# A change to a kernel

A Trainium2 kernel in Tile. Each change is traced through the code before it is run; then its result is given, and at the end why.

## The inputs

From the reference program:

~~~python
kernel_name = 'mk_macaron_d4_jaxref_r8_ad53f2'
~~~

The reference program's inputs, by name, type and shape:

~~~text
L0_attn_input_data: float32 [1, 2048, 128]
L0_attn_qk: float32 [128, 128]
L0_attn_ov: float32 [128, 128]
L0_ffn_W: float32 [128, 128]
L0_ffn_b: float32 [128]
L0_ffn_V_r: float32 [128, 32]
L0_ffn_C: float32 [128, 32]
L1_attn_a: float32 [32, 64]
L1_attn_b: float32 [32, 64]
L1_attn_c: float32 [32, 64]
L1_ffn_w12: float32 [8, 512, 128]
L1_ffn_w3: float32 [8, 128, 256]
L1_ffn_gate_w: float32 [8, 128]
L2_attn_Wq: float32 [128, 128]
L2_attn_bq: float32 [128]
L2_attn_Wk: float32 [128, 128]
L2_attn_bk: float32 [128]
L2_attn_Wv: float32 [128, 128]
L2_attn_bv: float32 [128]
L2_attn_Wo: float32 [128, 128]
L2_attn_bo: float32 [128]
L2_ffn_w_gate: int32 [384, 128]
L2_ffn_w_up: int32 [384, 128]
L2_ffn_w_down: int32 [128, 384]
L3_attn_Wq: float32 [128, 128]
L3_attn_bq: float32 [128]
L3_attn_Wk: float32 [128, 128]
L3_attn_bk: float32 [128]
L3_attn_Wv: float32 [128, 128]
L3_attn_bv: float32 [128]
L3_attn_Wo: float32 [128, 128]
L3_attn_bo: float32 [128]
L3_ffn_q_w: float32 [128, 128]
L3_ffn_k_w: float32 [128, 128]
L3_ffn_v_w: float32 [128, 128]
L3_ffn_out_w: float32 [128, 128]
L3_ffn_gate_w: float32 [128, 128]
L3_ffn_gate_b: float32 [128]
L3_ffn_scale_w: float32 [16, 8]
L3_ffn_n1_g: float32 [128]
L3_ffn_n1_b: float32 [128]
L3_ffn_n2_g: float32 [128]
L3_ffn_n2_b: float32 [128]
L3_ffn_moe_gate_w: float32 [128, 8]
L3_ffn_moe_gate_b: float32 [8]
L3_ffn_w1: float32 [8, 128, 256]
L3_ffn_b1: float32 [8, 256]
L3_ffn_ln_g: float32 [8, 256]
L3_ffn_ln_b: float32 [8, 256]
L3_ffn_w2: float32 [8, 256, 128]
L3_ffn_b2: float32 [8, 128]
L3_ffn_res_scale: float32 [8]
~~~

## The kernel

This version passes the check below. Parts that the changes do not touch are left out, as marked.

~~~python
import math
from contextlib import ExitStack
import numpy as np
import concourse.bass as bass
import concourse.tile as tile
from concourse import mybir
from concourse._compat import with_exitstack
from concourse.masks import make_identity
F32 = mybir.dt.float32
F32R = mybir.dt.float32r
I32 = mybir.dt.int32
U32 = mybir.dt.uint32
AF = mybir.ActivationFunctionType
ALU = mybir.AluOpType
AX = mybir.AxisListType
PSUM = bass.MemoryType.PSUM
DRAM = bass.MemoryType.DRAM
P = 128
S = 2048
D = 128
NT = S // P
CW = 512
NC = S // CW
TC = CW // P
E = 8
NH = 16
HD = 8
NG = 4
NEG = -1.0e30
NK = 32
KD = 64
NP = NK // 2
NK_SCAN = 4
XT = (S - 1) // P
WTN = 516
@with_exitstack
def tile_macaron(ctx: ExitStack, tc: tile.TileContext, a: dict, out: bass.AP):
# ... lines 38 to 45 left out
        src = a[name] if src is None else src
# ... lines 47 to 56 left out
    order = {"pinned": False, "mode": "free"}
    def pin(ins):
        if order["pinned"]:
# ... lines 60 to 65 stand in the diff
    make_identity(nc, ident)
    anti = const.tile([P, P], F32, name="anti")
# ... lines 68 to 87 left out
    nc.gpsimd.iota(iota_i, pattern=[[1, E]], base=0, channel_multiplier=0)
    iota = const.tile([P, E], F32, name="iota")
# ... lines 90 to 92 left out
    before = const.tile([P, P], F32, name="before")
# ... lines 94 to 99 left out
    nc.gpsimd.iota(iota_pi, pattern=[[1, P]], base=0, channel_multiplier=0)
    iota_p = const.tile([P, P], F32, name="iota_p")
    nc.vector.tensor_copy(iota_p, iota_pi)
    iota_x = iota_p[:, 0 : E + XT]
    token_i = const.tile([P, NT], I32, name="token_i")
    nc.gpsimd.iota(token_i, pattern=[[P, NT]], base=0, channel_multiplier=1)
# ... lines 106 to 108 left out
    nc.gpsimd.iota(pidx_i, pattern=[[0, 1]], base=0, channel_multiplier=1)
    pidx = const.tile([P, 1], F32, name="pidx")
    nc.vector.tensor_copy(pidx, pidx_i)
    nc.vector.tensor_single_scalar(pidx_i, pidx_i, E - 1, op=ALU.bitwise_and)
    pidx8 = const.tile([P, 1], F32, name="pidx8")
    nc.vector.tensor_copy(pidx8, pidx_i)
    kr_in = []
    for n in ("shift", "aT", "bT", "cT"):
        kr_in.append(const.tile(list(a[n].shape), F32, name=n))
        loads[len(kr_in) % 2].dma_start(out=kr_in[-1], in_=a[n])
    x = const.tile([P, NT, D], F32, name="x")
    for c in range(NC):
        loads[c % 2].dma_start(
            out=x[:, c * TC : (c + 1) * TC, :],
            in_=a["x"][c * CW : (c + 1) * CW, :].rearrange("(t p) d -> p t d", p=P),
# ... lines 124 to 159 stand in the diff
        return v[:, c * TC : (c + 1) * TC, :]
    def layernorm_chunk(src, dst, c):
        norm(tiles_of(src, c), tiles_of(dst, c))
    def layernorm(src, dst):
# ... lines 164 to 177 left out
    def bias_to_x(c, row):
        xs = x[:, c * TC : (c + 1) * TC, :]
# ... lines 180 to 186 stand in the diff
            for t in range(TC):
                i = c * TC + t
                mm(ps[:, t, :], lhsT[:, i * P : (i + 1) * P], weight)
            add_to_x(c, ps, scale)
    def top2(pool, logits):
        NT = logits.shape[1]
# ... lines 193 to 196 left out
        def wide(v):
            return v.unsqueeze(2).to_broadcast([P, NT, E])
        idx = iota.unsqueeze(1).to_broadcast([P, NT, E])
# ... lines 200 to 222 stand in the diff
            _, xnT = normed(psum)
            for c in range(NC):
                bias_to_x(c, w["l0_b"])
            project_to_x(psum, xnT, w["weff"], 0.5)
    def l0_weights(pool):
# ... lines 228 to 230 left out
        with tc.tile_pool(name="l0w_ps", bufs=1, space=PSUM) as psum:
# ... lines 232 to 237 left out
        scale = 1.0 / math.sqrt(D)
# ... lines 239 to 260 left out
                pr = sb.tile([P, S], F32, tag="pr", name="pr")
# ... lines 262 to 266 left out
                    sc = ps_s.tile([P, half], F32, tag="sc", name="sc")
# ... lines 268 to 297 left out
                po = ps_1.tile([P, D], F32, tag="po", name="po")
# ... lines 299 to 333 left out
            A = mats.tile([P, NP, KD], F32, tag="A", name="A")
# ... lines 335 to 369 left out
                    A2 = mats.tile([P, NP, KD], F32, tag="A", name="A")
# ... lines 371 to 452 left out
            sb1 = es.enter_context(tc.tile_pool(name="m1", bufs=1))
# ... lines 454 to 459 left out
            logits = sb1.tile([P, NT, E], F32, name="logits")
# ... lines 461 to 479 left out
                    po = psum.tile([P, TC, D], F32, tag="po", name="po")
# ... lines 481 to 499 left out
    def ring(name, tag="w", shape=(P, CW), bufs=10):
        return pools["ring"].tile(list(shape), F32, tag=tag, name=name, bufs=bufs)
    def wide_tile(name):
        return ring(name, "pr", (P, WTN), 11)
    def banks(name):
        return pools["sc"].tile([P, 2, CW], F32, tag="sc", name=name)
    def bank(name):
        if order["mode"] == "drain":
            return banks(name)[:, 0, :]
        return pools["tp"].tile([P, CW], F32, tag="tp", name=name)
    def out_bank(name):
# ... lines 511 to 517 stand in the diff
            evac(dst, src)
    def queue():
        turn["q"] += 1
        return nc.scalar if order["mode"] in ("free", "fill") and turn["q"] % 2 else nc.sync
    def chain(tasks):
        for task in tasks:
# ... lines 524 to 526 left out
        for task in tasks:
            for _ in task:
                pass
    def four(ps):
        return ps.rearrange("p (t d) -> p t d", d=D)
    def normed_chunk(c, xn, xnT):
        norm(tiles_of(x, c), xn, on_act=order["mode"] != "drain")
        yield 2
        ps = bank("xn_tp")
# ... lines 536 to 539 left out
    def l2_chunk(c, w):
        HB = 3
        xn = ring("xn_t", "xn_t", (P, TC, D), 2)
        xc = ring("xc")
        yield from normed_chunk(c, xn, xc)
        hid = []
        for hb in range(HB):
            ps = banks("gu")
            mm(ps[:, 0, :], w["l2_wgT"][:, hb * P : (hb + 1) * P], xc)
            mm(ps[:, 1, :], w["l2_wuT"][:, hb * P : (hb + 1) * P], xc)
            h = ring("hid")
            if order["mode"] == "free":
                nc.scalar.activation(h, ps[:, 0, :], AF.Silu, scale=1.0)
# ... lines 553 to 561 stand in the diff
        for t in range(TC):
            for hb in range(HB):
                mm(po[:, t * P : (t + 1) * P], hid[hb][:, t * P : (t + 1) * P], w["l2_wdT"][:, hb, :],
                   start=hb == 0, stop=hb == HB - 1)
        add_to_x(c, four(po), 0.5)
        yield 1
    class Heads:
        causal = False
# ... lines 570 to 575 stand in the diff
            yield from self.project(which, c, hi.bitcast(F32R), lo.bitcast(F32R))
            parts = (hi, lo, lo, hi) if which == "q" else (hi, lo)
            d = (dq if which == "q" else dk)[c]
            for n, part in enumerate(parts):
                queue().dma_start(out=d[:, n * HD : (n + 1) * HD, :], in_=part)
            if which == "q":
# ... lines 582 to 598 stand in the diff
            yield from self.send("k", c)
            if c == 0:
                yield from self.send("q", 0)
        def value(self, c):
# ... lines 603 to 607 left out
            dst = va_flat[:, c * TC : (c + 1) * TC, 0 : NH * (HD + 1)].rearrange(
                "p t (h r) -> p t h r", r=HD + 1
            )[:, :, :, 0:HD]
            self.put_values(dst, ps.rearrange("p (t h d) -> p t h d", t=TC, d=HD))
            self.valued.add(c)
            yield 1
        def query(self, c):
# ... lines 615 to 635 stand in the diff
            self.xnT[c] = ring("xnT", "xnT", (P, CW), 4)
            yield from normed_chunk(c, xn, self.xnT[c])
        def project(self, which, c, hi, lo):
            tables = list(self.tables(c))
            cols = self.wp[self.pre + "_bcol"]
            n = 0 if which == "q" else 2
            ps = banks("pj")
            for k, half in enumerate("AB"):
# ... lines 644 to 660 stand in the diff
        def finish(self, c, ctxT):
            ps = bank("proj")
            for t in range(TC):
                mm(ps[:, t * P : (t + 1) * P], ctxT[:, t * P : (t + 1) * P], self.wp[self.pre + "_o"])
            add_to_x(c, four(ps), 1.0)
            yield 1
    class GatedHeads(Heads):
# ... lines 668 to 672 left out
        def normed(self, c):
            self.rows[c] = ring("rows", "rows", (P, TC, D), 4)
            self.xnT[c] = ring("xnT", "xnT", (P, CW), 4)
            yield from normed_chunk(c, self.rows[c], self.xnT[c])
        def project(self, which, c, hi, lo):
# ... lines 678 to 684 stand in the diff
                yield 1
                ps = bank("sg_ps")
# ... lines 687 to 694 stand in the diff
        def put_values(self, dst, ps):
            put(dst, ps)
        def finish(self, c, ctxT):
            w = self.w
            ps = bank("g_ps")
# ... lines 700 to 725 stand in the diff
                nc.sync.dma_start(
                    out=qp[j * KD : j * KD + KR + 2, :, :].bitcast(F32),
# ... lines 728 to 761 stand in the diff
                transpose(
                    pt[:, t * P : (t + 1) * P], mt[:, t, :, :].rearrange("p s h -> p (s h)")
                )
            mT = small.tile([8, CW], F32R, tag="h_mT", name="h_mT")
            nc.scalar.copy(mT, pt)
            for s in range(4):
                r = (s % 2) * KD + KR
                nc.sync.dma_start(
                    out=qp[r : r + 2, s // 2, :].bitcast(F32), in_=mT[2 * s : 2 * s + 2, :].bitcast(F32)
                )
        outs = {}
        weighted = {}
        def weight(u, kb, p):
            qc, g = u
            qp, _ = queries[u]
            diag = causal and kb >= qc * TC
            off = (kb - qc * TC) * P if diag else 0
            tiles = []
            for j in range(2):
                sc = pools["tp"].tile([P, CW], F32, tag="tp", name="st")
                r = slice(j * KD, (j + 1) * KD)
                mm(sc[:, off:], kp[r, 2 * g + p, kb * P : (kb + 1) * P], qp[r, p, off:])
# ... lines 784 to 790 stand in the diff
                nc.scalar.activation(pr[:, off:CW], sc[:, off:], AF.Exp, scale=A.scale)
                weighted.setdefault((u, kb), []).append(pr)
        def accumulate(u, kb, part):
            qc, g = u
            nkb = (qc + 1) * TC if causal else NT
            off = (kb - qc * TC) * P if causal and kb >= qc * TC else 0
            lo, hi = max(off, part * CW // 2), (part + 1) * CW // 2
# ... lines 798 to 810 left out
        def close(u):
            qc, g = u
# ... lines 813 to 818 left out
            for t in range(TC):
# ... lines 820 to 827 stand in the diff
            if g == NG - 1:
                yield 1
                ctx_c = contexts.pop(qc)
# ... lines 831 to 833 left out
                ctxT = ring("ctxT")
                nc.scalar.copy(ctxT, ps)
# ... lines 836 to 851 stand in the diff
        last = None
# ... lines 853 to 875 stand in the diff
                if w:
                    weight(*w, p)
                if s:
                    score(*s, p)
# ... lines 880 to 906 stand in the diff
        A.current = False
        left = [task for _, task in sorted(waiting, key=lambda e: e[0])]
        for c in range(followed, NC):
            left += follow(c)
# ... lines 911 to 917 left out
    def bc(row, n):
        return row.unsqueeze(1).to_broadcast([P, n, row.shape[1]])
    def col(v, n=E):
        return v.unsqueeze(2).to_broadcast([P, v.shape[1], n])
    class Experts:
        F = 256
        FB = F // P
        NX = E + XT
# ... lines 926 to 928 left out
        def small_tile(self, shape, name, dtype=F32):
            return pools["x1"].tile(list(shape), dtype, tag=name, name=name)
        def begin(self):
            self.rank = self.small_tile([P, NT], "rank")
            self.chosen = self.small_tile([P, NT], "chosen")
# ... lines 934 to 940 stand in the diff
            w, sb = self.w, pools["x2"]
            rank, chosen, oh, rw, count = self.rank, self.chosen, self.oh, self.rw, self.count
# ... lines 943 to 950 stand in the diff
            )
            ps = bank("xx_tp")
            for t in range(TC):
                transpose(ps[:, t * P : (t + 1) * P], xc[:, t, :])
            xT = ring("xT")
            put(xT, ps)
            yield 1
            pl = bank("pl")[:, 0 : TC * E].rearrange("p (t e) -> p t e", e=E)
# ... lines 959 to 999 stand in the diff
            first_wts = []
            for s in range(E):
                first_wts.append(wide_tile("wt"))
                nc.sync.dma_start(out=first_wts[s], in_=a["b3_wt"][s * P : (s + 1) * P, :])
            finish_all(carried)
            for c in range(NC):
                bias_to_x(c, w["b3_n2b"])
            F, FB, NX = self.F, self.FB, self.NX
            rank, chosen, oh, count = self.rank, self.chosen, self.oh, self.count
# ... lines 1009 to 1067 stand in the diff
            def turned(b):
                s0, n = groups[b]
                sel = ring("sel", "ctx_c", (P, TC, D), 2)[0 : 2 * E, :, :].bitcast(F32R)
# ... lines 1071 to 1093 left out
            def first_product(b):
                s0, n = groups[b]
                g = made[b]
                mv = sb.tile([P, TC, 2], F32, tag="mv", name="mv", bufs=2)
                ps = banks("ph")
                ph = [ps[:, k // 2, k % 2 * F : (k % 2 + 1) * F] for k in range(n)]
                for k in range(n):
# ... lines 1101 to 1113 stand in the diff
                s0, n = groups[b]
                g = made[b]
                g["hT"] = [ring("hT") for _ in range(FB)]
                pts = [bank("h_tp") for _ in range(FB)]
# ... lines 1118 to 1127 left out
            def second_product(b):
                s0, n = groups[b]
                g = made.pop(b)
                po = out_bank("po")
                for k in range(n):
                    out_k = po[:, k * P : (k + 1) * P]
                    mm(out_k, g["sel"][:, k, :], b_2, stop=False)
                    for fb in range(FB):
# ... lines 1136 to 1142 stand in the diff
                )
            order["pinned"] = True
            turned(0)
            first_product(0)
            for b in range(len(groups)):
# ... lines 1148 to 1151 left out
                if more:
# ... lines 1153 to 1175 stand in the diff
            return [chain([tail(NC - 1), *after(NC - 1)])]
    def l3_weights(pool):
# ... lines 1178 to 1185 left out
        with tc.tile_pool(name="b3bias", bufs=1) as tmp:
# ... lines 1187 to 1196 left out
    og = dram.tile([(E + XT) * P, D], F32, name="og")
    rest = dram.tile([KD, CW], F32, name="rest")
    dk = [dram.tile([NH, 2 * HD, CW], F32, name=f"dk{c}") for c in range(NC)]
# ... lines 1200 to 1209 left out
        kp = pool.tile([P, NH // 2, S], F32R, name="kp")
# ... lines 1211 to 1246 left out
    kp, va_flat, qps = head_buffers(heads)
    pools["ring"] = ctx.enter_context(tc.tile_pool(name="ring", bufs=1))
    pools["x1"] = ctx.enter_context(tc.tile_pool(name="x1", bufs=1))
    pools["x2"] = ctx.enter_context(tc.tile_pool(name="x2", bufs=1))
    pools["tp"] = ctx.enter_context(tc.tile_pool(name="tp_ps", bufs=3, space=PSUM))
    pools["sc"] = ctx.enter_context(tc.tile_pool(name="sc_ps", bufs=2, space=PSUM))
    pools["av"] = ctx.enter_context(tc.tile_pool(name="av_ps", bufs=1, space=PSUM))
# ... lines 1254 to 1258 left out
    rope2, rope3 = RopeHeads("l2", w2, False), RopeHeads("l3", w3, True)
    gated = [GatedHeads(w3) for _ in range(2)]
    experts = [Experts(w3, g) for g in gated]
# ... lines 1262 to 1271 stand in the diff
    w = np.asarray(w)
    return w.reshape(*w.shape[:-1], NH, HD)[..., order].reshape(w.shape)
# ... lines 1274 to 1283 left out
    same = list(range(HD))
# ... lines 1285 to 1311 left out
    for pre, nm, t, oa, ob in (
        ("l2", "L2_attn", False, same, swap), ("l3", "L3_attn", True, odd_a, odd_b),
    ):
# ... lines 1315 to 1340 left out
        ], axis=2).reshape(E * P, WTN),
# ... lines 1342 to 1357 left out
~~~

## The check

Each version is built for the chip and then run in the instruction-level simulator with its race detector on. The run must end, and the outputs must be finite and agree with the reference within bounds. A version can fail by a data race, a semaphore race, a deadlock, NaN or inf, wrong values, a read of memory that it has not written, or a refusal by the build. The simulator fills memory that was never written with NaN and refuses most reads of bytes that still belong to an earlier tile. Tile gives a tile its slot at its first write; tiles of one tag take their slots in the order in which the code first writes them, while other ready work may be reordered; a deadlock over slots is found when the kernel is built. The race detector takes semaphore waits and drains, with what follows from them, as order. Queue order serves between TensorE's matmuls and transposes, except in the row-tile case below; on another engine it does not order a compute instruction's write after an earlier compute instruction's read, whatever the distance. It also counts as data races, when nothing orders them, two engines on one PSUM bank and 32-partition quadrant, reads included; two matmuls from different row tiles of one tiling mode into one bank and quadrant; and two Pool instructions in which different Q7 cores both read or both write the same 16 partitions, the cores being counted from each operand's start partition. A wait on an engine's compute instruction covers its earlier compute instructions. Most reads of SBUF or PSUM bytes last written under another tensor's name are refused, padding included.

## Change 1, to the kernel above

~~~diff
--- before.py
+++ after.py
@@ -60,6 +60,16 @@
             tc.keep_in_program_order(ins)
     def mm(dst, lhsT, rhs, start=True, stop=True):
         pin(nc.tensor.matmul(dst, lhsT=lhsT, rhs=rhs, start=start, stop=stop))
+    class Ordered:
+        def __getattr__(self, name):
+            method = getattr(nc.vector, name)
+            def call(*args, **kw):
+                ins = method(*args, **kw)
+                if order["mode"] in ("core", "drain"):
+                    tc.keep_in_program_order(ins)
+                return ins
+            return call
+    vec = Ordered()
     def transpose(dst, src):
         pin(nc.tensor.transpose(dst, src, ident))
     ident = const.tile([P, P], F32, name="ident")
@@ -124,36 +134,36 @@
         )
     def inv_sqrt(pool, var, shape, tag):
         v = pool.tile(shape, F32, tag=tag + "_v", name=tag + "_v")
-        nc.vector.tensor_scalar_add(v, var, 1e-5)
+        vec.tensor_scalar_add(v, var, 1e-5)
         g = pool.tile(shape, I32, tag=tag + "_g", name=tag + "_g")
-        nc.vector.tensor_single_scalar(g, v.bitcast(I32), 1, op=ALU.logical_shift_right)
-        nc.vector.tensor_scalar(g, g, -1.0, float(0x5F3759DF), ALU.mult, ALU.add)
+        vec.tensor_single_scalar(g, v.bitcast(I32), 1, op=ALU.logical_shift_right)
+        vec.tensor_scalar(g, g, -1.0, float(0x5F3759DF), ALU.mult, ALU.add)
         r = pool.tile(shape, F32, tag=tag + "_r", name=tag + "_r")
         prev = g.bitcast(F32)
         for _ in range(3):
             h = pool.tile(shape, F32, tag=tag + "_h", name=tag + "_h")
-            nc.vector.tensor_tensor(h, prev, prev, ALU.mult)
-            nc.vector.scalar_tensor_tensor(h, h, -0.5, v, ALU.mult, ALU.mult)
-            nc.vector.scalar_tensor_tensor(r, h, 1.5, prev, ALU.add, ALU.mult)
+            vec.tensor_tensor(h, prev, prev, ALU.mult)
+            vec.scalar_tensor_tensor(h, h, -0.5, v, ALU.mult, ALU.mult)
+            vec.scalar_tensor_tensor(r, h, 1.5, prev, ALU.add, ALU.mult)
             prev = r
         return r
     def norm(src, dst, on_act=False):
         stats = small.tile([P, TC, 6], F32, tag="ln_stats", name="ln_stats")
         mv = small.tile([P, TC, 2], F32, tag="ln_mv", name="ln_mv")
         for t in range(TC):
-            nc.vector.bn_stats(stats[:, t, :], src[:, t, :])
-            nc.vector.bn_aggr(mv[:, t, :], stats[:, t, :])
+            vec.bn_stats(stats[:, t, :], src[:, t, :])
+            vec.bn_aggr(mv[:, t, :], stats[:, t, :])
         rstd = inv_sqrt(small, mv[:, :, 1], [P, TC], "ln")
         if on_act:
             nb = small.tile([P, TC], F32, tag="ln_nb", name="ln_nb")
-            nc.vector.scalar_tensor_tensor(nb, mv[:, :, 0], -1.0, rstd, ALU.mult, ALU.mult)
+            vec.scalar_tensor_tensor(nb, mv[:, :, 0], -1.0, rstd, ALU.mult, ALU.mult)
         for t in range(TC):
             if on_act:
                 nc.scalar.activation(
                     dst[:, t, :], src[:, t, :], AF.Identity, bias=nb[:, t : t + 1], scale=rstd[:, t : t + 1]
                 )
             else:
-                nc.vector.tensor_scalar(
+                vec.tensor_scalar(
                     dst[:, t, :], src[:, t, :], mv[:, t, 0:1], rstd[:, t : t + 1], ALU.subtract, ALU.mult
                 )
     def tiles_of(v, c):
@@ -180,7 +190,7 @@
         nc.gpsimd.tensor_tensor(xs, xs, row.unsqueeze(1).to_broadcast([P, TC, D]), ALU.add)
     def add_to_x(c, ps, scale):
         xs = x[:, c * TC : (c + 1) * TC, :]
-        nc.vector.scalar_tensor_tensor(xs, ps, scale, xs, ALU.mult, ALU.add)
+        vec.scalar_tensor_tensor(xs, ps, scale, xs, ALU.mult, ALU.add)
     def project_to_x(psum, lhsT, weight, scale):
         for c in range(NC):
             ps = psum.tile([P, TC, D], F32, tag="tp", name="proj")
@@ -200,23 +210,23 @@
         idx8 = iota8.unsqueeze(1).to_broadcast([P, NT, E])
         def first_max(values, n):
             m, i, oh, w = t2("m" + n), t2("i" + n), t3("oh" + n), t3("w")
-            nc.vector.tensor_reduce(m, values, AX.X, ALU.max)
-            nc.vector.tensor_tensor(w, values, wide(m), ALU.is_equal)
-            nc.vector.scalar_tensor_tensor(w, w, -float(E), idx8, ALU.mult, ALU.add)
-            nc.vector.tensor_reduce(i, w, AX.X, ALU.min)
-            nc.vector.tensor_tensor(oh, wide(i), idx, ALU.is_equal)
+            vec.tensor_reduce(m, values, AX.X, ALU.max)
+            vec.tensor_tensor(w, values, wide(m), ALU.is_equal)
+            vec.scalar_tensor_tensor(w, w, -float(E), idx8, ALU.mult, ALU.add)
+            vec.tensor_reduce(i, w, AX.X, ALU.min)
+            vec.tensor_tensor(oh, wide(i), idx, ALU.is_equal)
             return m, i, oh
         m1, i1, oh1 = first_max(logits, "1")
         rest = t3("rest")
-        nc.vector.scalar_tensor_tensor(rest, oh1, NEG, logits, ALU.mult, ALU.add)
+        vec.scalar_tensor_tensor(rest, oh1, NEG, logits, ALU.mult, ALU.add)
         m2, i2, oh2 = first_max(rest, "2")
         e, den = t2("e"), t2("den")
-        nc.vector.tensor_tensor(e, m2, m1, ALU.subtract)
+        vec.tensor_tensor(e, m2, m1, ALU.subtract)
         nc.scalar.activation(e, e, AF.Exp)
-        nc.vector.tensor_scalar_add(den, e, 1.0)
+        vec.tensor_scalar_add(den, e, 1.0)
         p1, p2 = t2("p1"), t2("p2")
-        nc.vector.reciprocal(p1, den)
-        nc.vector.tensor_tensor(p2, e, p1, ALU.mult)
+        vec.reciprocal(p1, den)
+        vec.tensor_tensor(p2, e, p1, ALU.mult)
         return (p1, i1, oh1), (p2, i2, oh2)
     def l0_ffn(w):
         with tc.tile_pool(name="l0f_ps", bufs=2, space=PSUM) as psum:
@@ -511,7 +521,7 @@
         return pools["av"].tile([P, CW], F32, tag="av", name=name)
     def put(dst, src):
         if order["mode"] == "drain":
-            nc.vector.tensor_copy(dst, src)
+            vec.tensor_copy(dst, src)
         elif order["mode"] == "fill":
             nc.scalar.copy(dst, src)
         else:
@@ -553,9 +563,9 @@
                 scale = 1.0
             else:
                 nc.scalar.activation(h, ps[:, 0, :], AF.Tanh, scale=0.5)
-                nc.vector.scalar_tensor_tensor(h, h, 1.0, ps[:, 0, :], ALU.add, ALU.mult)
+                vec.scalar_tensor_tensor(h, h, 1.0, ps[:, 0, :], ALU.add, ALU.mult)
                 scale = 0.5
-            nc.vector.scalar_tensor_tensor(h, h, scale, ps[:, 1, :], ALU.mult, ALU.mult)
+            vec.scalar_tensor_tensor(h, h, scale, ps[:, 1, :], ALU.mult, ALU.mult)
             hid.append(h)
             yield 1
         po = bank("po")
@@ -570,6 +580,18 @@
         scale = 1.0 / math.sqrt(HD)
         def __init__(self):
             self.current = False
+            self.queries = {}
+            self.units = [(qc, g) for qc in range(NC) for g in range(NG)]
+            self.scores, self.weights = [], []
+            for u in self.units:
+                nk = u[0] + 1 if self.causal else NC
+                nkb = (u[0] + 1) * TC if self.causal else NT
+                if u == self.units[0]:
+                    self.scores += [(self, u, t, kc) for kc in range(nk) for t in range(TC)]
+                else:
+                    self.scores += [(self, u, t, kc) for t in range(TC) for kc in range(nk)]
+                self.weights += [(u, kb) for kb in range(nkb)]
+            self.scored = 0
             self.waiting_keys, self.loaded, self.sent, self.valued, self.ready = [], set(), set(), set(), set()
         def send(self, which, c):
             hi, lo = ring("hi"), ring("lo")
@@ -582,17 +604,24 @@
                 self.sent.add(c)
             elif self.current:
                 self.load_keys(c)
+            elif order["mode"] == "drain":
+                self.load_keys(c, (0,))
+                self.waiting_keys.append((c, (1,)))
             else:
-                self.waiting_keys.append(c)
+                self.waiting_keys.append((c, (0, 1)))
             yield 1
-        def load_keys(self, c):
-            for j in range(2):
-                for n in range(2):
-                    r = j * KD + n * 2 * HD
-                    nc.sync.dma_start(
-                        out=kp[r : r + 2 * HD, :, c * CW : (c + 1) * CW].bitcast(F32), in_=rows_of(dk[c], j)
-                    )
-            self.loaded.add(c)
+        def load_keys(self, c, halves=(0, 1)):
+            for h in halves:
+                ps = slice(4 * h, 4 * h + 4)
+                for j in range(2):
+                    for n in range(2):
+                        r = j * KD + n * 2 * HD
+                        nc.sync.dma_start(
+                            out=kp[r : r + 2 * HD, ps, c * CW : (c + 1) * CW].bitcast(F32),
+                            in_=rows_of(dk[c], j)[:, ps, :],
+                        )
+            if 0 in halves:
+                self.loaded.add(c)
         def prepare(self, c):
             yield from self.normed(c)
             self.ready.add(c)
@@ -615,21 +644,22 @@
             yield from self.send("q", c)
     def round_hi(hi, full):
         if order["mode"] == "drain":
-            nc.vector.tensor_copy(hi, full)
+            vec.tensor_copy(hi, full)
         else:
             nc.scalar.copy(hi, full)
     def rows_of(d, j):
         return d.rearrange("(p j) r w -> j r p w", j=2)[j]
     class RopeHeads(Heads):
         def __init__(self, pre, wp, causal):
+            self.pre, self.wp, self.causal = pre, wp, causal
             super().__init__()
-            self.pre, self.wp, self.causal = pre, wp, causal
             self.v_weight = wp[pre + "_v"]
             self.xnT = {}
         def tables(self, c):
             for name in ("cos", "sin"):
                 t = ring(name)
-                nc.gpsimd.dma_start(out=t, in_=a[f"{self.pre}_{name}"][:, c * CW : (c + 1) * CW])
+                where = nc.sync if order["mode"] == "free" else nc.gpsimd
+                where.dma_start(out=t, in_=a[f"{self.pre}_{name}"][:, c * CW : (c + 1) * CW])
                 yield t
         def normed(self, c):
             xn = ring("xn_t", "xn_t", (P, TC, D), 2)
@@ -644,17 +674,17 @@
                 mm(ps[:, k, :], self.wp[f"{self.pre}_{which}{half}"], self.xnT[c])
             turned = [ring("rot") for _ in range(2)]
             for k in range(2):
-                nc.vector.scalar_tensor_tensor(
+                vec.scalar_tensor_tensor(
                     turned[k], ps[:, k, :], cols[:, n + k : n + k + 1], tables[k], ALU.add, ALU.mult
                 )
-            engine = nc.vector if order["mode"] == "drain" else nc.gpsimd
+            engine = vec if order["mode"] == "drain" else nc.gpsimd
             engine.tensor_tensor(turned[0], turned[0], turned[1], ALU.add)
             round_hi(hi, turned[0])
             engine.tensor_tensor(lo, turned[0], hi.bitcast(F32), ALU.subtract)
             yield 1
         def put_values(self, dst, ps):
             bv = self.wp[self.pre + "_bv"].rearrange("p (h d) -> p h d", d=HD)
-            nc.vector.tensor_tensor(dst, ps, bv.unsqueeze(1).to_broadcast([P, TC, NH, HD]), ALU.add)
+            vec.tensor_tensor(dst, ps, bv.unsqueeze(1).to_broadcast([P, TC, NH, HD]), ALU.add)
         def value(self, c):
             yield from super().value(c)
             bias_to_x(c, self.wp[self.pre + "_bo"])
@@ -678,7 +708,7 @@
             ps = bank(which + "_ps")
             mm(ps, self.w["b3_" + which], self.xnT[c])
             full = ps
-            engine = nc.vector
+            engine = vec
             if which == "q":
                 full = ring("full")
                 put(full, ps)
@@ -687,8 +717,8 @@
                 mm(ps, self.w["b3_sw"], full)
                 sg = ring("sg")
                 nc.scalar.activation(sg, ps, AF.Tanh, scale=0.5)
-                engine = nc.vector if order["mode"] == "drain" else nc.gpsimd
-                nc.vector.scalar_tensor_tensor(full, sg, 1.0, full, ALU.add, ALU.mult)
+                engine = vec if order["mode"] == "drain" else nc.gpsimd
+                vec.scalar_tensor_tensor(full, sg, 1.0, full, ALU.add, ALU.mult)
             round_hi(hi, full)
             engine.tensor_tensor(lo, full, hi.bitcast(F32), ALU.subtract)
             yield 1
@@ -700,26 +730,25 @@
             mm(ps, w["b3_g"], ctxT)
             sg = ring("sg")
             nc.scalar.activation(sg, ps, AF.Tanh, bias=w["b3_gb"], scale=0.5)
-            nc.vector.tensor_scalar(sg, sg, 0.5, 0.5, ALU.mult, ALU.add)
-            nc.vector.tensor_tensor(sg, sg, ctxT, ALU.mult)
+            vec.tensor_scalar(sg, sg, 0.5, 0.5, ALU.mult, ALU.add)
+            vec.tensor_tensor(sg, sg, ctxT, ALU.mult)
             yield 1
             ps = bank("o_ps")
             for t in range(TC):
                 mm(ps[:, t * P : (t + 1) * P], sg[:, t * P : (t + 1) * P], w["b3_o"])
-            nc.vector.tensor_tensor(self.rows[c], self.rows[c], four(ps), ALU.add)
+            vec.tensor_tensor(self.rows[c], self.rows[c], four(ps), ALU.add)
             yield 1
-    def attend(A, carried, follow):
+    def attend(A, carried, follow, after=None):
         causal = A.causal
         KR = 4 * HD
         HV = HD + 1
         A.current = True
-        for c in A.waiting_keys:
-            A.load_keys(c)
-        units = [(qc, g) for qc in range(NC) for g in range(NG)]
-        queries = {}
-        def begin(u):
+        for c, halves in A.waiting_keys:
+            A.load_keys(c, halves)
+        units, queries, weights = A.units, A.queries, A.weights
+        def begin(B, u):
             qc, g = u
-            assert qc in A.sent
+            assert qc in B.sent
             qp = qps[turn["qp"] % len(qps)]
             turn["qp"] += 1
             for j in range(2):
@@ -728,34 +757,36 @@
                     in_=rows_of(dq[qc], j)[:, 2 * g : 2 * g + 2, :],
                 )
             mx = small.tile([P, TC, 4, NC], F32, tag="h_mx", name="h_mx")
-            queries[u] = qp, mx
-        def score(u, t, kc, p):
+            B.queries[u] = qp, mx
+        def score(B, u, t, kc, p):
             qc, g = u
-            qp, mx = queries[u]
-            diag = causal and kc == qc
+            qp, mx = B.queries[u]
+            diag = B.causal and kc == qc
             wd = (t + 1) * P if diag else CW
             sc = banks("sn")
             for j in range(2):
                 r = slice(j * KD, (j + 1) * KD)
-                mm(sc[:, j, :wd], qp[r, p, t * P : (t + 1) * P],
-                   kp[r, 2 * g + p, kc * CW : kc * CW + wd])
+                pin(nc.tensor.matmul(
+                    sc[:, j, :wd], lhsT=qp[r, p, t * P : (t + 1) * P],
+                    rhs=kp[r, 2 * g + p, kc * CW : kc * CW + wd], start=True, stop=True,
+                ))
             if diag:
-                nc.vector.tensor_tensor(
+                vec.tensor_tensor(
                     sc[:, :, wd - P : wd], sc[:, :, wd - P : wd],
                     mask_qk.unsqueeze(1).to_broadcast([P, 2, P]), ALU.add,
                 )
-            nc.vector.tensor_reduce(mx[:, t, 2 * p : 2 * p + 2, kc], sc[:, :, :wd], AX.X, ALU.max)
+            vec.tensor_reduce(mx[:, t, 2 * p : 2 * p + 2, kc], sc[:, :, :wd], AX.X, ALU.max)
         def maxima(u):
             qc, g = u
             qp, mx = queries[u]
             nk = qc + 1 if causal else NC
             m = small.tile([P, TC, 4], F32, tag="h_m", name="h_m")
-            nc.vector.tensor_reduce(m, mx[:, :, :, :nk], AX.X, ALU.max, negate=True)
+            vec.tensor_reduce(m, mx[:, :, :, :nk], AX.X, ALU.max, negate=True)
             mr = small.tile([P, TC, 4], F32R, tag="h_mr", name="h_mr")
-            nc.vector.tensor_copy(mr, m)
+            vec.tensor_copy(mr, m)
             mt = small.tile([P, TC, 4, 2], F32, tag="h_mt", name="h_mt")
-            nc.vector.tensor_copy(mt[:, :, :, 0], mr.bitcast(F32))
-            nc.vector.tensor_tensor(mt[:, :, :, 1], m, mr.bitcast(F32), ALU.subtract)
+            vec.tensor_copy(mt[:, :, :, 0], mr.bitcast(F32))
+            vec.tensor_tensor(mt[:, :, :, 1], m, mr.bitcast(F32), ALU.subtract)
             yield 1
             pt = bank("mt_ps")[0:8, :]
             for t in range(TC):
@@ -784,7 +815,7 @@
                 tiles.append(sc)
             for sc in tiles:
                 if diag:
-                    nc.vector.tensor_tensor(
+                    vec.tensor_tensor(
                         sc[:, off : off + P], sc[:, off : off + P], mask_kq, ALU.add
                     )
                 pr = wide_tile("pr")
@@ -820,8 +851,8 @@
                 transpose(pt[:, t * P : (t + 1) * P], ot[:, t * P : (t + 1) * P])
             pt4 = pt.rearrange("p (t s r) -> p t s r", t=TC, r=32)
             rd = small.tile([P, TC, 4], F32, tag="h_rd", name="h_rd")
-            nc.vector.reciprocal(rd, pt4[:, :, :, HD])
-            nc.vector.tensor_tensor(
+            vec.reciprocal(rd, pt4[:, :, :, HD])
+            vec.tensor_tensor(
                 contexts[qc][:, :, g * 32 : (g + 1) * 32].rearrange("p t (s d) -> p t s d", d=HD),
                 pt4[:, :, :, 0:HD], rd.unsqueeze(3).to_broadcast([P, TC, 4, HD]), ALU.mult,
             )
@@ -836,16 +867,8 @@
                 yield 1
                 yield from A.finish(qc, ctxT)
                 finished.add(qc)
-        begin(units[0])
-        scores, weights = [], []
-        for u in units:
-            nk = u[0] + 1 if causal else NC
-            nkb = (u[0] + 1) * TC if causal else NT
-            if u == units[0]:
-                scores += [(u, t, kc) for kc in range(nk) for t in range(TC)]
-            else:
-                scores += [(u, t, kc) for t in range(TC) for kc in range(nk)]
-            weights += [(u, kb) for kb in range(nkb)]
+        if units[0] not in queries:
+            begin(A, units[0])
         LAG = 4
         waiting = []
         ready = {}
@@ -853,23 +876,32 @@
         own = chain([A.value(c) for c in range(NC)] + [A.query(c) for c in range(1, NC)])
         beside = [[0, task] for task in (*carried, own)]
         followed = 0
-        order["pinned"] = True
-        n = ns = nw = 0
+        n = nw = 0
         while nw < len(weights) or last:
-            s = scores[ns] if ns < len(scores) else None
+            order["pinned"] = True
+            B = A if A.scored < len(A.scores) else after
+            s = B.scores[B.scored] if B and B.scored < len(B.scores) else None
             w = weights[nw] if nw < len(weights) else None
-            order["mode"] = "drain" if s is None else "core" if nw else "fill"
+            order["mode"] = "drain" if B is not A else "core" if nw else "fill"
             if w and (ready.get(w[0], n + 1) > n or w[1] // TC not in A.valued):
                 w = None
-            if s and units.index(s[0]) > units.index(weights[nw][0]) + 2:
+            if B is A:
+                if s and units.index(s[1]) > units.index(weights[nw][0]) + 2:
+                    s = None
+            elif s and s[1] != units[0]:
                 s = None
-            if s and s[2] not in A.loaded:
+            if s and s[3] not in B.loaded:
                 s = None
-            k = units.index(s[0]) + 1 if s and s[1:] == (0, 0) else len(units)
-            if k < len(units) and units[k][0] not in A.sent:
+            if s and B is not A and units[0] not in B.queries:
+                if 0 in B.sent:
+                    begin(B, units[0])
+                else:
+                    s = None
+            if s and s[1] not in B.queries:
                 s = None
-            elif k < len(units):
-                begin(units[k])
+            k = units.index(s[1]) + 1 if s and B is A else len(units)
+            if k < len(units) and units[k] not in queries and units[k][0] in A.sent:
+                begin(A, units[k])
             due = [e for e in waiting if e[0] <= n]
             waiting[:] = [e for e in waiting if e[0] > n]
             for p in range(2):
@@ -880,27 +912,29 @@
                 if last and accumulate(*last, p):
                     due.insert(0, (n, close(last[0])))
             for _, task in due:
-                after = next(task, None)
-                if after is not None:
-                    waiting.append((n + after, task))
+                later = next(task, None)
+                if later is not None:
+                    waiting.append((n + later, task))
             if order["mode"] == "drain":
                 while followed in finished:
                     beside.append([n, chain(follow(followed))])
                     followed += 1
+            order["pinned"] = order["mode"] != "fill"
             for entry in beside[:2]:
                 if entry[0] <= n:
-                    after = next(entry[1], None)
-                    if after is None:
+                    later = next(entry[1], None)
+                    if later is None:
                         beside.remove(entry)
                     else:
-                        entry[0] = n + after
+                        entry[0] = n + later
             last = w
             nw += w is not None
-            ns += s is not None
-            if s and (ns == len(scores) or scores[ns][0] != s[0]):
-                task = maxima(s[0])
-                waiting.append((n + next(task), task))
-                ready[s[0]] = n + LAG
+            if s:
+                B.scored += 1
+                if B is A and (A.scored == len(A.scores) or A.scores[A.scored][1] != s[1]):
+                    task = maxima(s[1])
+                    waiting.append((n + next(task), task))
+                    ready[s[1]] = n + LAG
             n += 1
         order["pinned"] = False
         order["mode"] = "free"
@@ -934,7 +968,7 @@
             self.oh = self.small_tile([P, NT, E], "oh")
             self.rw = self.small_tile([P, NT], "rw")
             self.count = self.small_tile([P, NT + 1, E], "count")
-            nc.vector.memset(self.count[:, 0, :], 0.0)
+            vec.memset(self.count[:, 0, :], 0.0)
         def route(self, c):
             if c == 0:
                 self.begin()
@@ -943,8 +977,8 @@
             ts_ = slice(c * TC, (c + 1) * TC)
             xc = self.heads.rows[c]
             norm(xc, xc, on_act=order["mode"] != "drain")
-            nc.vector.tensor_tensor(xc, xc, bc(w["b3_n1g"], TC), ALU.mult)
-            nc.vector.tensor_tensor(xc, xc, bc(w["b3_n1b"], TC), ALU.add)
+            vec.tensor_tensor(xc, xc, bc(w["b3_n1g"], TC), ALU.mult)
+            vec.tensor_tensor(xc, xc, bc(w["b3_n1b"], TC), ALU.add)
             yield 3
             nc.sync.dma_start(
                 out=xg[c * CW : (c + 1) * CW, :].rearrange("(t p) d -> p t d", p=P), in_=xc
@@ -959,41 +993,41 @@
             for t in range(TC):
                 mm(pl[:, t, :], xT[:, t * P : (t + 1) * P], w["b3_mg"])
             logits = sb.tile([P, TC, E], F32, tag="logits", name="logits")
-            nc.vector.tensor_tensor(logits, pl, bc(w["b3_mgb"], TC), ALU.add)
+            vec.tensor_tensor(logits, pl, bc(w["b3_mgb"], TC), ALU.add)
             (p1, i1, _), (p2, i2, _) = top2(sb, logits)
             wsum = sb.tile([P, TC], F32, tag="wsum", name="wsum")
-            nc.vector.tensor_tensor(wsum, p1, p2, ALU.add)
-            nc.vector.tensor_tensor(chosen[:, ts_], i1, i2, ALU.max)
-            nc.vector.tensor_tensor(oh[:, ts_, :], col(chosen[:, ts_]), bc(iota, TC), ALU.is_equal)
+            vec.tensor_tensor(wsum, p1, p2, ALU.add)
+            vec.tensor_tensor(chosen[:, ts_], i1, i2, ALU.max)
+            vec.tensor_tensor(oh[:, ts_, :], col(chosen[:, ts_]), bc(iota, TC), ALU.is_equal)
             yield 3
             pr = bank("rank_ps")[:, 0 : 2 * TC * E].rearrange("p (k t e) -> p k t e", k=2, e=E)
             mm(pr[:, 0, :, :], before, oh[:, ts_, :])
             mm(pr[:, 1, :, :], ones, oh[:, ts_, :])
             for t in range(TC):
                 i = c * TC + t
-                nc.vector.tensor_tensor(count[:, i + 1, :], pr[:, 1, t, :], count[:, i, :], ALU.add)
+                vec.tensor_tensor(count[:, i + 1, :], pr[:, 1, t, :], count[:, i, :], ALU.add)
             r3 = sb.tile([P, TC, E], F32, tag="r3", name="r3")
-            nc.vector.tensor_tensor(r3, pr[:, 0, :, :], count[:, ts_, :], ALU.add)
-            nc.vector.tensor_tensor(r3, r3, oh[:, ts_, :], ALU.mult)
-            nc.vector.tensor_reduce(rank[:, ts_], r3, AX.X, ALU.add)
+            vec.tensor_tensor(r3, pr[:, 0, :, :], count[:, ts_, :], ALU.add)
+            vec.tensor_tensor(r3, r3, oh[:, ts_, :], ALU.mult)
+            vec.tensor_reduce(rank[:, ts_], r3, AX.X, ALU.add)
             rank_i = sb.tile([P, TC], I32, tag="rank_i", name="rank_i")
-            nc.vector.tensor_copy(rank_i, rank[:, ts_])
-            nc.vector.tensor_single_scalar(rank_i, rank_i, P - 1, op=ALU.bitwise_and)
+            vec.tensor_copy(rank_i, rank[:, ts_])
+            vec.tensor_single_scalar(rank_i, rank_i, P - 1, op=ALU.bitwise_and)
             column = sb.tile([P, TC], F32, tag="column", name="column")
-            nc.vector.tensor_copy(column, rank_i)
+            vec.tensor_copy(column, rank_i)
             self.place[c] = ring("place", "xnT", (P, CW), 4)
             for t in range(TC):
                 i = c * TC + t
-                nc.vector.tensor_scalar(
+                vec.tensor_scalar(
                     self.place[c][:, t * P : (t + 1) * P], iota_p, column[:, t : t + 1], token[:, i : i + 1],
                     ALU.is_equal, ALU.mult,
                 )
             r3 = sb.tile([P, TC, E], F32, tag="r3", name="r3")
-            nc.vector.tensor_tensor(r3, oh[:, ts_, :], bc(w["b3_rs"], TC), ALU.mult)
-            nc.vector.tensor_reduce(rw[:, ts_], r3, AX.X, ALU.add)
-            nc.vector.tensor_tensor(rw[:, ts_], rw[:, ts_], wsum, ALU.mult)
-            nc.vector.tensor_scalar_add(wsum, wsum, 1.0)
-            nc.vector.tensor_tensor(xc, xc, col(wsum, D), ALU.mult)
+            vec.tensor_tensor(r3, oh[:, ts_, :], bc(w["b3_rs"], TC), ALU.mult)
+            vec.tensor_reduce(rw[:, ts_], r3, AX.X, ALU.add)
+            vec.tensor_tensor(rw[:, ts_], rw[:, ts_], wsum, ALU.mult)
+            vec.tensor_scalar_add(wsum, wsum, 1.0)
+            vec.tensor_tensor(xc, xc, col(wsum, D), ALU.mult)
             yield 1
         def run(self, carried, after):
             w = self.w
@@ -1009,59 +1043,59 @@
             small_tile = self.small_tile
             sb = pools["x2"]
             sel_1 = small_tile([2 * E, NX], "sel_1")
-            nc.vector.tensor_scalar(sel_1[:, :E], iota[0 : 2 * E, :], pidx8[0 : 2 * E, :], None, ALU.is_equal)
+            vec.tensor_scalar(sel_1[:, :E], iota[0 : 2 * E, :], pidx8[0 : 2 * E, :], None, ALU.is_equal)
             n_i = small_tile([P, E], "n_i", I32)
-            nc.vector.tensor_scalar(n_i, count[:, NT, :], 1.0, -1.0, ALU.max, ALU.add)
-            nc.vector.tensor_single_scalar(n_i, n_i, 7, op=ALU.logical_shift_right)
+            vec.tensor_scalar(n_i, count[:, NT, :], 1.0, -1.0, ALU.max, ALU.add)
+            vec.tensor_single_scalar(n_i, n_i, 7, op=ALU.logical_shift_right)
             extra = small_tile([P, E], "extra")
-            nc.vector.tensor_copy(extra, n_i)
+            vec.tensor_copy(extra, n_i)
             ends = [small_tile([P, 4 + E], f"ends{k}") for k in range(2)]
             for k in range(2):
-                nc.vector.memset(ends[k][:, 0:4], 0.0)
-            nc.vector.tensor_copy(ends[0][:, 4:], extra)
+                vec.memset(ends[k][:, 0:4], 0.0)
+            vec.tensor_copy(ends[0][:, 4:], extra)
             for k, sh in enumerate((1, 2, 4)):
-                nc.vector.tensor_tensor(
+                vec.tensor_tensor(
                     ends[(k + 1) % 2][:, 4:], ends[k % 2][:, 4:], ends[k % 2][:, 4 - sh : 4 + E - sh], ALU.add
                 )
             end = ends[1][:, 4:]
             first = small_tile([P, E], "first")
-            nc.vector.tensor_tensor(first, end, extra, ALU.subtract)
+            vec.tensor_tensor(first, end, extra, ALU.subtract)
             jump = small_tile([P, E], "jump")
-            nc.vector.tensor_scalar(jump, first, float(P), float(E * P - P), ALU.mult, ALU.add)
-            nc.vector.scalar_tensor_tensor(jump, iota, -float(P), jump, ALU.mult, ALU.add)
+            vec.tensor_scalar(jump, first, float(P), float(E * P - P), ALU.mult, ALU.add)
+            vec.scalar_tensor_tensor(jump, iota, -float(P), jump, ALU.mult, ALU.add)
             j3 = small_tile([P, NT, E], "j3")
-            nc.vector.tensor_tensor(j3, oh, bc(jump, NT), ALU.mult)
+            vec.tensor_tensor(j3, oh, bc(jump, NT), ALU.mult)
             slot = small_tile([P, NT], "slot")
-            nc.vector.tensor_reduce(slot, j3, AX.X, ALU.add)
+            vec.tensor_reduce(slot, j3, AX.X, ALU.add)
             far = small_tile([P, NT], "far")
-            nc.vector.tensor_scalar(far, rank, float(P), None, ALU.is_ge)
-            nc.vector.tensor_tensor(slot, slot, far, ALU.mult)
-            nc.vector.tensor_tensor(slot, slot, rank, ALU.add)
-            nc.vector.scalar_tensor_tensor(slot, chosen, float(P), slot, ALU.mult, ALU.add)
+            vec.tensor_scalar(far, rank, float(P), None, ALU.is_ge)
+            vec.tensor_tensor(slot, slot, far, ALU.mult)
+            vec.tensor_tensor(slot, slot, rank, ALU.add)
+            vec.scalar_tensor_tensor(slot, chosen, float(P), slot, ALU.mult, ALU.add)
             slot_i = small_tile([P, NT], "slot_i", I32)
-            nc.vector.tensor_copy(slot_i, slot)
+            vec.tensor_copy(slot_i, slot)
             tile_i = small_tile([P, NT], "tile_i", I32)
-            nc.vector.tensor_single_scalar(tile_i, slot_i, 7, op=ALU.logical_shift_right)
+            vec.tensor_single_scalar(tile_i, slot_i, 7, op=ALU.logical_shift_right)
             tile_f = small_tile([P, NT], "tile_f")
-            nc.vector.tensor_copy(tile_f, tile_i)
+            vec.tensor_copy(tile_f, tile_i)
             in_tile = small_tile([P, NT, NX], "in_tile")
-            nc.vector.tensor_tensor(in_tile, col(tile_f, NX), bc(iota_x, NT), ALU.is_equal)
+            vec.tensor_tensor(in_tile, col(tile_f, NX), bc(iota_x, NT), ALU.is_equal)
             ps = out_bank("who_ps")[:, 0:NX]
             for i in range(NT):
                 mm(ps, self.place[i // TC][:, i % TC * P : (i % TC + 1) * P], in_tile[:, i, :],
                    start=i == 0, stop=i == NT - 1)
             who = small_tile([P, NX], "who", U32)
-            nc.vector.tensor_copy(who, ps)
+            vec.tensor_copy(who, ps)
             g3 = small_tile([P, XT, E], "g3")
-            nc.vector.tensor_tensor(g3, col(iota_x[:, 0:XT]), bc(end, XT), ALU.is_ge)
+            vec.tensor_tensor(g3, col(iota_x[:, 0:XT]), bc(end, XT), ALU.is_ge)
             te = small_tile([P, XT], "te")
-            nc.vector.tensor_reduce(te, g3, AX.X, ALU.add)
-            nc.vector.tensor_scalar_min(te, te, float(E - 1))
+            vec.tensor_reduce(te, g3, AX.X, ALU.add)
+            vec.tensor_scalar_min(te, te, float(E - 1))
             w_row = small_tile([P, XT], "w_row")
-            nc.vector.tensor_scalar(w_row, te, float(P), pidx, ALU.mult, ALU.add)
+            vec.tensor_scalar(w_row, te, float(P), pidx, ALU.mult, ALU.add)
             w_row_i = small_tile([P, XT], "w_row_i", U32)
-            nc.vector.tensor_copy(w_row_i, w_row)
-            nc.vector.tensor_scalar(sel_1[:, E:], te[0 : 2 * E, :], pidx8[0 : 2 * E, :], None, ALU.is_equal)
+            vec.tensor_copy(w_row_i, w_row)
+            vec.tensor_scalar(sel_1[:, E:], te[0 : 2 * E, :], pidx8[0 : 2 * E, :], None, ALU.is_equal)
             b_1, b_2 = w["b3_b1s"], w["b3_b2s"]
             groups = [(s0, min(TC, NX - s0)) for s0 in range(0, NX, TC)]
             made = {}
@@ -1101,13 +1135,13 @@
                     mm(ph[k], g["sel"][:, k, :], b_1, stop=False)
                     mm(ph[k], g["gT"][:, k * P : (k + 1) * P], g["wts"][k][:, 0:F], start=False)
                     st = sb.tile([P, 6], F32, tag="st", name="st", bufs=2)
-                    nc.vector.bn_stats(st, ph[k])
-                    nc.vector.bn_aggr(mv[:, k, :], st)
+                    vec.bn_stats(st, ph[k])
+                    vec.bn_aggr(mv[:, k, :], st)
                 rs = inv_sqrt(sb, mv[:, :n, 1], [P, n], "rs")
                 pair = [ring("hn") for _ in range(2)]
                 g["hn"] = [pair[k // 2][:, k % 2 * F : (k % 2 + 1) * F] for k in range(n)]
                 for k in range(n):
-                    nc.vector.tensor_scalar(
+                    vec.tensor_scalar(
                         g["hn"][k], ph[k], mv[:, k, 0:1], rs[:, k : k + 1], ALU.subtract, ALU.mult
                     )
             def turned_back(b):
@@ -1136,7 +1170,7 @@
                         mm(out_k, g["hT"][fb][:, k * P : (k + 1) * P],
                            g["wts"][k][:, F + fb * D : F + (fb + 1) * D], start=False, stop=fb == FB - 1)
                 og_s = ring("og_s")
-                nc.vector.tensor_copy(og_s[:, : n * P], po[:, : n * P])
+                vec.tensor_copy(og_s[:, : n * P], po[:, : n * P])
                 nc.sync.dma_start(
                     out=og[s0 * P : (s0 + n) * P, :].rearrange("(k p) d -> p k d", p=P),
                     in_=four(og_s)[:, :n, :],
@@ -1153,23 +1187,26 @@
                     first_product(b + 1)
                 second_product(b)
             order["pinned"] = False
+            results = []
+            for c in range(NC):
+                results.append(four(wide_tile("yg")[:, 0:CW]))
+                for t in range(TC):
+                    i = c * TC + t
+                    nc.gpsimd.indirect_dma_start(
+                        results[c][:, t, :], None, og[:, :],
+                        bass.IndirectOffsetOnAxis(ap=slot_i[:, i : i + 1], axis=0),
+                    )
             def tail(c):
-                yg = four(ring("yg"))
+                yg = results[c]
                 y = self.heads.rows[c]
                 for t in range(TC):
                     i = c * TC + t
-                    nc.gpsimd.indirect_dma_start(
-                        yg[:, t, :], None, og[:, :],
-                        bass.IndirectOffsetOnAxis(ap=slot_i[:, i : i + 1], axis=0),
-                    )
-                for t in range(TC):
-                    i = c * TC + t
-                    nc.vector.scalar_tensor_tensor(
+                    vec.scalar_tensor_tensor(
                         y[:, t, :], yg[:, t, :], self.rw[:, i : i + 1], y[:, t, :], ALU.mult, ALU.add
                     )
                 norm(y, y, on_act=True)
-                nc.vector.tensor_tensor(y, y, bc(w["b3_n2g"], TC), ALU.mult)
-                nc.vector.tensor_tensor(tiles_of(x, c), tiles_of(x, c), y, ALU.add)
+                vec.tensor_tensor(y, y, bc(w["b3_n2g"], TC), ALU.mult)
+                vec.tensor_tensor(tiles_of(x, c), tiles_of(x, c), y, ALU.add)
                 yield 2
             for c in range(NC - 1):
                 finish_all([tail(c), *after(c)])
@@ -1262,10 +1299,10 @@
     for c in range(NC - 1):
         finish_all([l2_chunk(c, w2), rope2.prepare(c)])
     carried = [chain([l2_chunk(NC - 1, w2), rope2.prepare(NC - 1)])]
-    carried = attend(rope2, carried, lambda c: [l2_chunk(c, w2), gated[0].prepare(c)])
+    carried = attend(rope2, carried, lambda c: [l2_chunk(c, w2), gated[0].prepare(c)], gated[0])
     carried = attend(gated[0], carried, lambda c: [experts[0].route(c)])
     carried = experts[0].run(carried, lambda c: [rope3.prepare(c)])
-    carried = attend(rope3, carried, lambda c: [gated[1].prepare(c)])
+    carried = attend(rope3, carried, lambda c: [gated[1].prepare(c)], gated[1])
     carried = attend(gated[1], carried, lambda c: [experts[1].route(c)])
     finish_all(experts[1].run(carried, lambda c: [store(c)]))
 def _ordered(w, order):
~~~

### Trace

1. Hunks, in order.
 - `Ordered`/`vec`: in modes "core" and "drain" every `vec` instruction goes through `tc.keep_in_program_order`. `inv_sqrt`, `norm`, `add_to_x`, `top2`, `put`, `l2_chunk` now use `vec`.
 - `Heads.__init__`: `queries`, `units`, `scores`, `weights`, `scored` move onto the object. `RopeHeads` sets `causal` first.
 - `load_keys`: split into pair halves 0:4 and 4:8 of `kp`; in drain only half 0 is loaded early.
 - `tables`: sync queue in mode "free". `project`, `finish`, `maxima`, `weight`, `close`: `vec`.
 - `attend`: new `after`; `begin` and `score` take `B`; the first unit of the next heads may be scored during the drain; `begin` and pinning rules change.
 - `Experts.begin`, `route`, `run`: `vec`; tags of pool `x2` unchanged.
 - `run`: gathers hoisted into four `pr` tiles (`results`). Bottom calls pass `gated[0]`, `gated[1]`.

2. Does `self.causal` exist when the list is built? `RopeHeads` assigns it before `super().__init__()`, and `Heads` has the class value False. The constructor of `GatedHeads` is left out; the class value serves it. Tuples are now `(self, u, t, kc)`, and the loop reads `s[1]` and `s[3]`, which match `score(B, u, t, kc, p)`. Closed.

3. Can half 0 of `kp` be overwritten while the old heads still need it? `weight` reads pair `2 * g + p`. Half 0 holds pairs 0..3, so g = 0, 1. Scores of unit 15 are admitted only with `weights[nw][0]` at index 13 or more. Unit 15 has 4*4 = 16 scores and unit 13 has 16 key blocks, one of each per trip. The drain thus opens with the weights at about unit 14 = (3, 2), which reads pairs 4 and 5; unit 15 reads 6 and 7. `l2_chunk` and the key projection add further trips before `send("k", 0)` loads anything. Half 1 waits in `waiting_keys` for the next `attend`. Values hold.

4. Does the early score read keys that are present? `s[1] != units[0]` limits it to unit (0, 0), pairs 0 and 1, inside half 0, and `s[3] not in B.loaded` gates the chunk. Chunk 3 follows only after the drain, so unit (0, 0) cannot complete early and its `maxima` is not skipped. Query rows come from `begin(B, units[0])` after `0 in B.sent`. Closed.

5. Can the Python loop spin, since `begin` for unit k runs only while `s` is at unit k-1? The tightest case is the causal `rope3`: four scores per unit for qc = 0. Unit 3 is scored at about n = 12..15. The `own` chain reaches value 3 once chunk 3 is ready, near n = 5, and query 1 sends near n = 7 by the printed yields. `begin` for (1, 0) is then met during unit 3. Non-causal heads have 16 trips per unit. No spin is shown.

6. The gathers: `wide_tile("yg")` is tag `pr` with 11 slots; four are held by results, 512 of 516 columns are written and only those are read. The `og` writes precede the gathers in the code, and the DRAM tile carries the dependency. Tail 3 is carried into the next attention with seven slots left over at least. Closed.

7. What does the new Vector order do to the slots? Program order agrees with every data dependency, so only slot reuse can oppose it, for instance a Vector first write that waits for a slot whose last Vector reader stands later in the code. Tiles that live across a `yield` are the ones to examine.

8. `route` holds such a tile. `wsum = sb.tile([P, TC], F32, tag="wsum", name="wsum")` with `sb` = `pools["x2"]`, and that pool is `tc.tile_pool(name="x2", bufs=1)`. No `bufs` is given at the tile, so tag `wsum` has one slot. The first write is `vec.tensor_tensor(wsum, p1, p2, ALU.add)`. Then come `yield 3`, the rank matmuls, and at the end `vec.tensor_scalar_add(wsum, wsum, 1.0)` and `vec.tensor_tensor(xc, xc, col(wsum, D), ALU.mult)`.

9. Do two routes overlap in the code? In `attend(gated[0], ..., route)` there is no `after`, so once its scores are used up `B` is None and the mode is "drain". With the weights near unit 14, the contexts of qc = 0, 1, 2 are long closed, so `while followed in finished` appends routes 0, 1, 2 in one trip, all with the same n. `for entry in beside[:2]` steps route 0 and then route 1 in every trip; the earlier carried and own chains ended many trips before. The yields (3, then 1, then 3) are equal, so they run in lockstep.

10. Run it with n0 as the starting trip.
 - n0: norm of route 0, norm of route 1.
 - n0+3: transposes of both.
 - n0+4: route 0 writes wsum_0 and yields 3; then route 1, same trip, writes wsum_1 and yields 3.
 - n0+7: route 0 reads wsum_0 for the last time; then route 1.

 Vector program order is therefore: write wsum_0, write wsum_1, last read of wsum_0.

11. Does the single slot allow this? The write of wsum_1 needs the slot, free only after the last read of wsum_0. That read is a `vec` instruction in mode "drain", kept behind the write of wsum_1. Each waits for the other. Before the change, Vector work here was not kept in order: route 0's rank matmuls depend on `oh` of route 0, stand ahead of route 1's on the pinned TensorE, and do not need wsum_1, so route 0 could finish first. The new order removes that escape on every schedule.

12. Does a line separate the routes? `chain` is partly left out, but each follow is its own `beside` entry, and no `yield` printed in `route` waits on another chunk. `logits` and `r3` of the same pool are read before the next yield, so they do not close a cycle; `wsum` alone suffices.

13. Weighing: the key halves, early scores and gathers hold in the printed lines. The cycle over the one `wsum` slot, between the pinned Vector write of route 1 and the pinned last read of route 0, is certain on every schedule and is met while the kernel is built. The forecast is a deadlock over slots.

Verdict before the run: it deadlocks (chance of passing: 14 in 100).

### Result

The version deadlocked.

~~~text
DeadlockException: Deadlock detected!
Tile ends0_41638 (needed by I-41640, InstMemset from kernel.py::67) is waiting for a slot of tag 'ends0' (without tag= or offset=, a tile's tag is its name) of pool 'x1' (bufs=1); all of that tag's slots are held by ends0_24786.
Tile ends1_41639 (needed by I-41641, InstMemset from kernel.py::67) is waiting for a slot of tag 'ends1' (without tag= or offset=, a tile's tag is its name) of pool 'x1' (bufs=1); all of that tag's slots are held by ends1_24787.
Tile sel_1_41631 (needed by I-41632, InstTensorScalarPtr from kernel.py::67) is waiting for a slot of tag 'sel_1' (without tag= or offset=, a tile's tag is its name) of pool 'x1' (bufs=1); all of that tag's slots are held by sel_1_24779.
Tile sel_24916 (needed by I-24917, InstTensorCopy from kernel.py::1105) is waiting for a slot of tag 'ctx_c' of pool 'ring' (bufs=2); all of that tag's slots are held by ctx_c_22856, sel_24845.
Tile wsum_24108 (needed by I-24109, InstTensorTensor from kernel.py::67) is waiting for a slot of tag 'wsum' (without tag= or offset=, a tile's tag is its name) of pool 'x2' (bufs=1); all of that tag's slots are held by wsum_24068.
If the tiles on a line above must be live at the same time, raise bufs= for their tag or give some of them another tag.
  line 1391, in kernel: with tile.TileContext(nc) as tc:
~~~

## Trying a fix

Step 11 found this fault: I-24109, the write of wsum_24108, waits for the slot held by wsum_24068, tag `wsum`, pool `x2`, bufs=1. The `sel`, `sel_1` and `ends` lines likely follow from it. Two routes in lockstep need two slots.

~~~diff
--- before.py
+++ after.py
@@ -996,5 +996,5 @@
             vec.tensor_tensor(logits, pl, bc(w["b3_mgb"], TC), ALU.add)
             (p1, i1, _), (p2, i2, _) = top2(sb, logits)
-            wsum = sb.tile([P, TC], F32, tag="wsum", name="wsum")
+            wsum = sb.tile([P, TC], F32, tag="wsum", name="wsum", bufs=2)
             vec.tensor_tensor(wsum, p1, p2, ALU.add)
             vec.tensor_tensor(chosen[:, ts_], i1, i2, ALU.max)
~~~

`beside[:2]` steps at most two routes, so two slots let route 1 write before route 0's last read; route 2 takes a slot whose reads already stand earlier. The other tiles of `x2` in `route` are consumed before the next yield. The cost is one `[P, TC]` tile, 16 bytes a partition before padding. The remaining risk is a later fault that this deadlock hid, in the second pair of heads or the hoisted gathers. Chance of passing: 77 in 100.

The patched version passed the check.

The run confirms that a second `wsum` slot ends the deadlock and that no later fault stops the check; the patched version was not run on a chip. The patch cures the fault: two routes can each hold a `wsum`, and no order is added. It gives up neither the kept Vector order nor the overlap of routes, only one small tile of space.

## Why change 1 failed

Tile frees a slot only after the last use of the tile that holds it. Two instructions kept in program order therefore close a cycle when the earlier one is a first write that needs the slot and the later one is the use that frees it. The kept order is read from the code, where `vec` passes both to `tc.keep_in_program_order`; the message names the slot and the tile that holds it. Before the change these Vector instructions were free to be reordered, so the first route could finish first.

On a chip. The build stops while the instructions are being ordered, so no program exists and nothing reaches a chip.

The trace in hindsight. The forecast was right, and steps 8 to 11 decided it: they named the tag and the pool that the message names. Step 9's exact lockstep, with routes 0, 1 and 2 appended in one trip, rested on hand timing and on `chain`, partly left out; the result settles that two routes overlapped, not which ones. Step 5's `rope3` trip counts were estimates from printed yields. Step 3 counts trips of `l2_chunk` for every drain, but the `rope3` call follows with `gated[1].prepare(c)` alone; its conclusion rests on the position of the weights and does not need them. The key halves, early scores and gathers of steps 3, 4 and 6 stay in the patched version, which passes. Step 12's claim that `wsum` alone suffices is borne out too, since the patch alters nothing else.

To carry over. When a change keeps an engine's instructions in program order, count for each tag the tiles that the code order has live at once, above all tiles that live across a yield in interleaved tasks. If the tag has fewer slots than that, and the kept order, directly or through what its instructions wait for, puts the next first write ahead of the use that frees the slot, the build deadlocks.
